# Two gated feed-forward stages around windowed multi-head attention, with layer norms

A Trainium2 kernel in raw Bass for eight cores, and a series of changes to it. Each change is traced through the code, then its result is given.

The kernel runs 18 row tiles of 128 tokens through a gated feed-forward stage, a windowed attention stage of 22 software-pipelined steps, and the last 16 of them through a second feed-forward stage. The tensor engine does the matmuls into PSUM, the scalar engine evicts many of them and takes exponentials, the vector engine does normalisation, mixing, rotation and residuals, gpsimd computes the reciprocal deviations and softmax shifts, and sync issues transposing DMAs and stores. Activations live in eight slots of `xs_sb` and go through `xscr` between stages. The attention tiles reuse the SBUF bytes of the feed-forward tiles. Ordering between engines comes from counted semaphores, with DMA completions counted in units of 16.

## The inputs

The reference program's inputs, by name, type and shape, before any split over the cores:

~~~text
L0_attn_hidden_states: float32 [4, 4096, 1024]
L0_attn_Wqkv_kernel: float32 [1024, 3072]
L0_attn_Wqkv_bias: float32 [3072]
L0_attn_Wo_kernel: float32 [1024, 1024]
L0_attn_Wo_bias: float32 [1024]
L0_attn_rope_cache: float32 [256, 32, 2]
L0_ffn_W_r: float32 [1024, 1024]
L0_ffn_W_k: float32 [1024, 1024]
L0_ffn_W_v: float32 [1024, 1024]
L0_ffn_mu_r: float32 [1024]
L0_ffn_mu_k: float32 [1024]
~~~

## The kernel

This version passes the check below. Parts that the changes do not touch are left out, as marked.

~~~python
import numpy as np
import ml_dtypes
import concourse.bass as bass
import concourse.mybir as mybir
from concourse.bass_utils import run_bass_kernel_spmd
from contextlib import ExitStack
F32 = mybir.dt.float32
F16 = mybir.dt.float16
BF16 = mybir.dt.bfloat16
AF = mybir.ActivationFunctionType
ALU = mybir.AluOpType
AX = mybir.AxisListType
AP = bass.AP
NH, HD, DM = 16, 64, 1024
NT = 18
FIRST, LAST = 2, 17
GROUPS = {1: [[0, 1], [2, 3, 4, 5], [6, 7, 8, 9], [10, 11, 12, 13], [14, 15, 16, 17]],
          3: [[2, 3], [4, 5, 6, 7], [8, 9, 10, 11], [12, 13, 14, 15], [16, 17]]}
BLOCKS = {1: ["k0", "r0", "k1", "v0", "r1", "v1", "k2", "r2", "v2", "k3", "r3", "v3", "k4", "r4", "v4"],
          3: ["k0", "r0", "v0", "k1", "r1", "v1", "k2", "r2", "v2", "k3", "r3", "v3", "k4", "r4", "v4"]}
PAIRS = {st: [(g, tl[2 * i:2 * i + 2], 256 * i) for g, tl in enumerate(GROUPS[st]) for i in range(len(tl) // 2)]
         for st in GROUPS}
PAIRS_TO = {st: [sum(1 for p in PAIRS[st] if p[0] <= g) for g in range(len(GROUPS[st]))] for st in GROUPS}
# ... lines 24 to 38 left out
UN, UK = units_of_ffn()
ORDER_KIND = {st: [None] * sum(1 for key in UN if key[0] == st) for st in GROUPS}
for _key, _n in UN.items():
    ORDER_KIND[_key[0]][_n] = (_key[1], UK[_key])
LN_LIST = [(1, t) for t in range(NT)] + [(2, t) for t in range(8)] + [(2, "H")] + [(2, t) for t in range(8, NT)]
LN_LIST += [(3, t) for t in range(FIRST, LAST + 1)]
LN = {key: n for n, key in enumerate(LN_LIST)}
PE_TRANSPOSED = 6
def tp_of(key):
    n = LN[key]
    if n < PE_TRANSPOSED:
        return "tev", n + 1
    if key == (2, "H"):
        return "hw", 16
    before = sum(1 for m in range(PE_TRANSPOSED, n + 1) if m % 2 == n % 2 and LN_LIST[m] != (2, "H"))
    return f"tp{n % 2}", 16 * before
def slot(ph, t):
    return t % 8 if ph == 1 else (t + 2) % 8
def slot_counts(plan):
    count, at = [0] * 8, {}
    for ph, t in plan:
        count[slot(ph, t)] += 16
        at[ph, t] = count[slot(ph, t)]
    return at
BY_POOL = [(2, t) for t in range(NT)] + [(3, t) for t in range(FIRST, FIRST + 8)]
LD = slot_counts([(1, t) for t in range(NT)] + [(3, t) for t in range(FIRST + 8, LAST + 1)])
LD.update(slot_counts(BY_POOL))
STO = slot_counts([(1, t) for t in range(NT)] + [(3, t) for t in range(FIRST, LAST + 1)])
STO.update(slot_counts([(2, t) for t in range(FIRST, LAST + 1)]))
def ld_sem(ph, t):
    return f"{'ldg' if (ph, t) in BY_POOL else 'ld'}{slot(ph, t)}"
def sto_sem(ph, t):
    return f"{'stg' if ph == 2 else 'sto'}{slot(ph, t)}"
STEPS = 22
# ... lines 73 to 98 left out
def kv_slot(t):
    return 5 if t == 1 else t % 5
def window(i):
    return [0, 1, 2] if i == 1 else [i - 1, i, i + 1 if i < LAST else 1]
def build_nc():
# ... lines 104 to 115 left out
    cs_d = dt("cs", [128, 2, 3, 64], F32, kind="ExternalInput").ap()
    ident_d = dt("identx", [128, 128], F16, kind="ExternalInput").ap()
    gates_d = dt("gates", [128, 3, 256], BF16, kind="ExternalInput").ap()
    bsel_d = dt("bsel", [128, 1], F32, kind="ExternalInput").ap()
    out_d = dt("out", [16 * 128, DM], F32, kind="ExternalOutput").ap()
    xscr = dt("xscr", [NT * 128, DM], F32).ap()
    nscr = dt("nscr", [NT + 1, 256], F32).ap()
    hscr = dt("hscr", [1, DM], F16).ap()
    st = ExitStack()
    sb = lambda n, s, d: st.enter_context(nc.sbuf_tensor(n, s, d))
    xs_sb = sb("xs_sb", [128, 8, DM], F32)
    wk_sb = sb("wk_sb", [128, 8, DM], F16)
    wr_sb = sb("wr_sb", [128, 8, DM], F16)
    wv_sb = sb("wv_sb", [128, 8, DM], F16)
    def shared(name, others):
        with ExitStack() as s0:
            tiles = [s0.enter_context(nc.sbuf_tensor(*o)) for o in others]
        return [sb(name, [128, 8, DM], F16)] + tiles
    wo_sb, th1 = shared("wo_sb", [("th1", [128, 4, DM], F32)])
    wq_sb, th3 = shared("wq_sb", [("th3", [128, 4, DM], F32)])
    wka_sb, xk30, xr30 = shared("wka_sb", [("xk30", [128, 8, 512], F16), ("xr30", [128, 8, 512], F16)])
    wva_sb, xk31, xr31 = shared("wva_sb", [("xk31", [128, 8, 512], F16), ("xr31", [128, 8, 512], F16)])
    FFN_W = dict(k=wk_sb, r=wr_sb, v=wv_sb)
    ATT_W = dict(q=wq_sb, k=wka_sb, v=wva_sb, o=wo_sb)
    ln_tm = sb("ln_tm", [128, 2, DM], F16)
    ident = sb("ident", [128, 128], F16)
    row0 = sb("row0", [128, 128], F16)
    gates_sb = sb("gates_sb", [128, 3, 256], BF16)
    mu_sb = sb("mu_sb", [128, 16], F32)
    negmu = sb("negmu", [128, 16], F32)
    bsel_sb = sb("bsel_sb", [128, 1], F32)
    bns = sb("bns", [128, 2, 12], F32)
    mv = sb("mv", [128, 4, 4], F32)
    consts = sb("consts", [128, 2], F32)
    hraw = sb("hraw", [128, 8], F16)
    hcol = sb("hcol", [128, 8], F16)
    knq = sb("knq", [128, NT + 1, 2], F32)
    nall = sb("nall", [128, 128, 2], F32)
    kq = sb("kq", [128, NT + 1, 2], F32)
    cb = sb("cb", [128, NT], F32)
    cbt = sb("cbt", [128, 2], F32)
    nrm = sb("nrm", [128, NH], F32)
    zs = sb("zs", [128, 2, 4], F32)
    rt = sb("rt", [128, 2, 3, 64], F16)
    ffn, att = {}, {}
    FFN_TILES = [("lnf", [128, 2, 8, 272], F16), ("d_fm", [128, 8, 256], F16), ("t_sb", [128, 2, 512], F32),
                 ("kf0", [128, 8, 512], F16), ("kf1", [128, 8, 512], F16),
                 ("xk0", [128, 8, 512], F16), ("xr0", [128, 8, 512], F16),
                 ("xk1", [128, 8, 512], F16), ("xr1", [128, 8, 512], F16)]
    ATT_TILES = [("ln2fm", [128, 2, 8, 128], F16), ("bqk", [128, 2 * DM], F16), ("k_tm", [128, DM], F16),
                 ("q_tm", [128, DM], F16), ("krot", [128, DM], F16), ("qrot", [128, DM], F16), ("t1", [128, DM], F16),
                 ("t2", [128, DM], F16), ("sqn", [128, DM], BF16), ("attn_tm", [128, 2, DM], F16),
                 ("probs", [128, 3, 768], BF16), ("attnfm", [128, 8, 128], F16), ("qT", [128, 4, 8, 128], F16),
                 ("kT", [128, 6, 8, 128], F16), ("vaug", [128, 6, NH * 65], F16),
                 ("bvt_sb", [128, 8], F16), ("bo16", [128, DM], F16)]
    with ExitStack() as s1:
        for n, s, d in FFN_TILES:
            ffn[n] = s1.enter_context(nc.sbuf_tensor(n, s, d))
    with ExitStack() as s2:
        for n, s, d in ATT_TILES:
            att[n] = s2.enter_context(nc.sbuf_tensor(n, s, d))
    pj = st.enter_context(nc.psum_tensor("pj", [128, 2, 512], F32))
    pv = st.enter_context(nc.psum_tensor("pv", [128, 2, 512], F32))
    sc = st.enter_context(nc.psum_tensor("sc", [128, 2, 1024], F32))
    def bank(st_, n):
        b = (n + (2 if st_ == 3 else 0)) % 8
        if b < 2:
            return pj[:, b, :]
        if b < 4:
            return pv[:, b - 2, :]
        return sc[:, (b - 4) // 2, 512 * (b % 2):512 * (b % 2) + 512]
    names = ["cst", "idn", "wk0", "wk1", "wr0", "wr1", "wv", "wq", "wka", "wva", "wo", "hw", "hr", "gb", "gc", "tpe", "tev",
             "tp0", "tp1", "stt", "rs", "ap", "dve", "pl", "pre", "hc"]
    names += [f"{n}{i}" for n in ("ld", "sto", "ldg", "stg") for i in range(8)]
    for stg in (1, 3):
        names += [f"{n}_{stg}" for n in ("pc", "mxk", "mxr", "mk", "mr", "mv", "ek", "er", "sq", "ev", "rd")]
    names += ["mu", "ea", "eo", "kb", "qb", "rk", "rq", "sqk", "sqq", "one", "kn", "qn", "nw", "nr", "kq", "cb", "zero",
              "tk", "tq", "ta", "score", "exp", "gate", "pvd", "nm"]
    S = {n: st.enter_context(nc.semaphore(n)) for n in names}
    xtile = lambda ph, t: xs_sb[:, slot(ph, t), :]
    xkb = {1: [ffn["xk0"], ffn["xk1"]], 3: [xk30, xk31]}
    xrb = {1: [ffn["xr0"], ffn["xr1"]], 3: [xr30, xr31]}
    thb = {1: th1, 3: th3}
    kfb = [ffn["kf0"], ffn["kf1"]]
    lnf, d_fm, t_sb = ffn["lnf"], ffn["d_fm"], ffn["t_sb"]
    bo_in = att["attn_tm"][0:1, 0, :]
    def gpsimd_program(g):
        own = [0]
        def step(inst):
            own[0] += 1
            return inst.then_inc(S["pl"], 1)
        def weights(dst, src, cols, sem, lo=0, n=DM):
            g.dma_start(dst[:, :, lo:lo + n],
                        AP(src.tensor, cols + lo, [[src.shape[1], 128], [128 * src.shape[1], 8], [1, n]])
                        ).then_inc(S[sem], 16)
        def rstd(n):
            s = n % 4
            g.wait_ge(S["stt"], n + 1)
            step(g.tensor_scalar(mv[:, s, 2:3], mv[:, s, 1:2], 1e-5, None, ALU.add))
            g.wait_ge(S["pl"], own[0])
            g.tensor_tensor(mv[:, s, 3:4], mv[:, s, 2:3], consts[:, 0:1], ALU.pow).then_inc(S["rs"], 1)
        def chunk(dst, src, cols, c, sem):
            g.dma_start(dst[:, c, :], AP(src.tensor, c * 128 * src.shape[1] + cols, [[src.shape[1], 128], [1, DM]])
                        ).then_inc(S[sem], 16)
        def load(ph, t):
            src = xscr[t * 128:(t + 1) * 128, :]
            g.dma_start(xtile(ph, t), src).then_inc(S[ld_sem(ph, t)], 16)
# ... lines 223 to 226 left out
        for n in range(2):
            rstd(n)
        weights(wk_sb, wk_d, 0, "wk1", 512, 512)
        for n in range(2, 4):
            rstd(n)
        weights(wr_sb, wr_d, 0, "wr0", 0, 512)
        weights(wr_sb, wr_d, 0, "wr1", 512, 512)
        weights(wv_sb, wv_d, 0, "wv")
        for n in range(4, 6):
            rstd(n)
        done = 0
        for gr in (2, 3, 4):
            for t in GROUPS[1][gr]:
                rstd(LN[1, t])
            g.wait_ge(S["pc_1"], PAIRS_TO[1][gr])
            upto = {2: 8, 3: 16, 4: 24}[gr]
            for c in range(done, upto):
                if c < 8:
                    chunk(wka_sb, wqkv_d, DM, c, "wka")
                elif c < 16:
                    chunk(wva_sb, wqkv_d, 2 * DM, c - 8, "wva")
                else:
                    chunk(wq_sb, wqkv_d, 0, c - 16, "wq")
            done = upto
        for t in range(4):
            g.wait_ge(S[sto_sem(1, t + 10)], STO[1, t + 10])
            g.wait_ge(S[sto_sem(1, t)], STO[1, t])
            load(2, t)
        for t in range(2):
            rstd(LN[2, t])
        g.wait_ge(S["mxr_1"], len(PAIRS[1]))
        g.dma_start(att["bqk"][:, :], AP(wqkvb_d.tensor, 0, [[0, 128], [1, 2 * DM]])).then_inc(S["gb"], 16)
        g.wait_ge(S["mk_1"], UK[1, "k", "all"])
        g.wait_ge(S["mr_1"], UK[1, "r", "all"])
        g.wait_ge(S["rd_1"], UK[1, "v", "all"])
        g.dma_start(bo_in, wob_d).then_inc(S["gc"], 16)
        g.dma_start(att["bvt_sb"][:, :], bvt_d).then_inc(S["gc"], 16)
        for t in range(4, 8):
            g.wait_ge(S[sto_sem(1, t + 10)], STO[1, t + 10])
            g.wait_ge(S[sto_sem(1, t)], STO[1, t])
            load(2, t)
        def stabiliser(i):
            a, b, c = window(i)
            g.wait_ge(S["kq"], i + 2)
            step(g.tensor_scalar(cbt[:, 0:1], kq[:, a, 0:1], kq[:, b, 0:1], kq[:, c, 0:1], ALU.max, ALU.max))
            g.wait_ge(S["pl"], own[0])
            step(g.tensor_tensor(cbt[:, 1:2], cbt[:, 0:1], kq[:, i + 1, 1:2], ALU.mult))
            g.wait_ge(S["pl"], own[0])
            step(g.tensor_tensor(cbt[:, 0:1], cbt[:, 1:2], consts[:, 1:2], ALU.pow))
            g.wait_ge(S["pl"], own[0])
            g.tensor_scalar(cb[:, i:i + 1], cbt[:, 0:1], -0.125, None, ALU.mult).then_inc(S["cb"], 1)
        for t in range(STEPS):
            if t >= 1 and t + 1 < NT:
                rstd(LN[2, t + 1])
            if FIRST <= t - 5 <= LAST:
                j = t - 5
                g.wait_ge(S["eo"], EO[t - 1, "o", 1])
                g.dma_start(xscr[j * 128:(j + 1) * 128, :], xtile(2, j)).then_inc(S[sto_sem(2, j)], 16)
            if t < 4:
                for c in (2 * t, 2 * t + 1):
                    chunk(wo_sb, wo_d, 0, c, "wo")
            if t == 4:
                g.wait_ge(S["ap"], LN[2, 0] + 1)
                load(2, 8)
            if t == 18:
                for u in (2, 3):
                    rstd(LN[3, u])
            if t == 19:
                for u in (4, 5):
                    rstd(LN[3, u])
            if 1 <= t - 2 <= LAST:
                stabiliser(t - 2)
            if 10 <= t + 3 < NT:
                g.wait_ge(S[sto_sem(2, t - 5)], STO[2, t - 5])
                load(2, t + 3)
            if t >= 15:
                g.wait_ge(S[sto_sem(2, t - 5)], STO[2, t - 5])
                g.wait_ge(S[sto_sem(2, t - 13)], STO[2, t - 13])
                load(3, t - 13)
            if t == 6:
                rstd(LN[2, "H"])
                g.wait_ge(S["ap"], LN[2, "H"] + 1)
                load(2, 9)
        g.wait_ge(S["eo"], EO[21, "o", 1])
        g.dma_start(xscr[LAST * 128:(LAST + 1) * 128, :], xtile(2, LAST)).then_inc(S[sto_sem(2, LAST)], 16)
        g.wait_ge(S[sto_sem(2, LAST)], STO[2, LAST])
        g.wait_ge(S[sto_sem(2, 9)], STO[2, 9])
        load(3, 9)
        for u in range(6, LAST + 1):
            rstd(LN[3, u])
        for sn in ("wk0", "wk1", "wr0", "wr1", "wv"):
            g.wait_ge(S[sn], 16)
        for sn in ("wq", "wka", "wva", "wo"):
            g.wait_ge(S[sn], 128)
    def sync_program(y):
        def load(ph, t):
            src = x0_d if ph == 1 else xscr
            y.dma_start(xtile(ph, t), src[t * 128:(t + 1) * 128, :]).then_inc(S[ld_sem(ph, t)], 16)
        def ffn_transpose(stg, t):
            p = next(i for i, pr in enumerate(PAIRS[stg]) if t in pr[1])
            o = 16 + 128 * PAIRS[stg][p][1].index(t)
            y.wait_ge(S["ap"], LN[stg, t] + 1)
            if p >= 2:
                y.wait_ge(S[f"mxr_{stg}"], p - 1)
                y.wait_ge(S[f"pc_{stg}"], p)
            y.dma_start(lnf[:, p % 2, :, o:o + 128], ln_tm[:, LN[stg, t] % 2, :], transpose=True
                        ).then_inc(S[tp_of((stg, t))[0]], 16)
        def ffn_store(stg, t):
            g = next(i for i, tl in enumerate(GROUPS[stg]) if t in tl)
            y.wait_ge(S[f"rd_{stg}"], UK[stg, "v", g, (GROUPS[stg][g].index(t), 1)] + 1)
            dst = xscr[t * 128:(t + 1) * 128, :] if stg == 1 else out_d[(t - FIRST) * 128:(t - FIRST + 1) * 128, :]
            y.dma_start(dst, xtile(stg, t)).then_inc(S[sto_sem(stg, t)], 16)
        def load_after_store(ph, t):
            y.wait_ge(S[sto_sem(ph, t - 8)], STO[ph, t - 8])
            if ph == 3:
                y.wait_ge(S[sto_sem(2, t)], STO[2, t])
            load(ph, t)
        def ffn_sync(stg):
            for g in range(len(GROUPS[stg])):
# ... lines 346 to 352 left out
                        ffn_transpose(stg, t)
                if stg == 1 and g == 3:
                    for t in range(2):
                        y.wait_ge(S["ap"], LN[2, t] + 1)
                        if t == 0:
                            y.wait_ge(S["mxr_1"], len(PAIRS[1]))
                        y.dma_start(att["ln2fm"][:, t % 2, :, :], ln_tm[:, LN[2, t] % 2, :], transpose=True
                                    ).then_inc(S[tp_of((2, t))[0]], 16)
        ffn_sync(1)
        for t in range(STEPS):
            if 1 <= t <= NT + 1:
                y.wait_ge(S["nw"], 16 * t)
                if t >= 2:
                    y.wait_ge(S["kq"], t - 1)
                y.dma_start(nall[:, :, :], AP(nscr.tensor, 256 * (t - 1), [[0, 128], [2, 128], [1, 2]])
                            ).then_inc(S["nr"], 16)
            if t >= 1 and t + 1 < NT:
                y.wait_ge(S["ap"], LN[2, t + 1] + 1)
                y.wait_ge(S["mu"], U2[t - 1, "v", 1] + 1)
                y.dma_start(att["ln2fm"][:, (t + 1) % 2, :, :], ln_tm[:, LN[2, t + 1] % 2, :], transpose=True
                            ).then_inc(S[tp_of((2, t + 1))[0]], 16)
            if 1 <= t - 4 <= LAST:
                i = t - 4
                y.wait_ge(S["nm"], 4 * i)
                if i >= 2:
                    y.wait_ge(S["mu"], U2[i + 3, "o", 1] + 1)
                y.dma_start(att["attnfm"][:, :, :], att["attn_tm"][:, i % 2, :], transpose=True
                            ).then_inc(S["ta"], 16)
            if t < NT:
                y.wait_ge(S["rk"], t + 1)
                if t >= 5:
                    y.wait_ge(S["score"], 8 * (t - 4))
                if t == 0:
                    y.wait_ge(S["mu"], 1)
                y.dma_start(att["kT"][:, kv_slot(t), :, :], att["krot"][:, :], transpose=True).then_inc(S["tk"], 16)
            if t <= NT:
                y.wait_ge(S["kn"], min(t + 1, NT))
                if t >= 2:
                    y.wait_ge(S["qn"], t - 1)
                y.dma_start(nscr[t:t + 1, :].rearrange("a (p b) -> (a p) b", b=2), knq[:, t, :]
                            ).then_inc(S["nw"], 16)
            if 1 <= t < NT:
                y.wait_ge(S["rq"], t)
                if t >= 5:
                    y.wait_ge(S["score"], 8 * (t - 4))
                y.dma_start(att["qT"][:, t % 4, :, :], att["qrot"][:, :], transpose=True).then_inc(S["tq"], 16)
            if t == 6:
                y.wait_ge(S["ap"], LN[2, "H"] + 1)
                y.dma_start(hscr, ln_tm[127:128, LN[2, "H"] % 2, :]).then_inc(S["hw"], 16)
            if t == 7:
                y.wait_ge(S["hw"], 16)
                y.dma_start(hraw[:, :], AP(hscr.tensor, 0, [[1, 128], [128, 8]]), allow_slow_non_contiguous=True
                            ).then_inc(S["hr"], 16)
            if t in (18, 19):
                for u in ((2, 3) if t == 18 else (4, 5)):
                    if u == 2:
                        y.wait_ge(S["tk"], 16 * NT)
                        y.wait_ge(S["tq"], 16 * (NT - 1))
                        y.wait_ge(S["mu"], U2[LAST, "v", 1] + 1)
                    ffn_transpose(3, u)
        for t in (6, 7):
            ffn_transpose(3, t)
        ffn_sync(3)
        for t in range(LAST - 7, LAST + 1):
            y.wait_ge(S[sto_sem(3, t)], STO[3, t])
    def transposed(a, t):
        p = t // 2
        a.wait_ge(S["tpe"], t + 1)
        if p == 2:
            a.wait_ge(S["mxr_1"], 1)
            a.wait_ge(S["pc_1"], 2)
        a.activation(lnf[:, p % 2, :, 16 + 128 * (t % 2):144 + 128 * (t % 2)],
                     sc[:, t % 2, :].rearrange("p (c n) -> p c n", c=8), AF.Copy).then_inc(S["tev"], 1)
    def ffn_act(a, stg):
        for b in BLOCKS[stg]:
            kind, g = b[0], int(b[1:])
            n = 128 * len(GROUPS[stg][g])
            if stg == 1 and b == "k0":
                for t in range(4):
                    transposed(a, t)
            if stg == 1 and b == "r0":
# ... lines 434 to 460 left out
    def scalar_program(a):
        def load(t):
            a.dma_start(xtile(1, t), x0_d[t * 128:(t + 1) * 128, :]).then_inc(S[ld_sem(1, t)], 16)
        load(0)
        load(1)
        a.dma_start(ident[:, :], ident_d).then_inc(S["idn"], 16)
        load(2)
        load(3)
        for o, i in ((mu_sb[:, :], mu_d), (bsel_sb[:, :], bsel_d), (gates_sb[:, :, :], gates_d)):
            a.dma_start(o, i).then_inc(S["cst"], 16)
        a.dma_start(t_sb[:, 0, 0:384], cs_d.rearrange("p a b d -> p (a b d)")).then_inc(S["cst"], 16)
        for t in range(4, 8):
            load(t)
        ffn_act(a, 1)
        for t in range(STEPS):
            i = t - 3
            for n in range(8):
                if 1 <= i <= LAST:
                    p = 8 * (i - 1) + n
                    a.wait_ge(S["score"], p + 1)
                    if n == 0:
                        a.wait_ge(S["cb"], i)
                    if p >= 3:
                        a.wait_ge(S["pvd"], p - 2)
                    a.activation(att["probs"][:, p % 3, :].rearrange("p (e k) -> p e k", e=2),
                                 AP(sc, (p % 2) * 1024, [[2048, 128], [512, 2], [1, 384]]), AF.Exp,
                                 bias=cb[:, i:i + 1], scale=0.125).then_inc(S["exp"], 1)
                un = units_of_step(t)
                u = un[n] if n < len(un) else None
                if u is not None and u[0] in "kqv":
# ... lines 491 to 494 left out
                    if name == "k":
                        if t >= 1:
                            a.wait_ge(S["rk"], t)
                            a.wait_ge(S["sqk"], t)
                        dst = att["k_tm"][:, 512 * js:512 * (js + 1)]
                    elif name == "q":
                        if t >= 2:
                            a.wait_ge(S["rq"], t - 1)
                            a.wait_ge(S["sqq"], t - 1)
                        dst = att["q_tm"][:, 512 * js:512 * (js + 1)]
                    else:
                        if t == 0:
# ... lines 507 to 511 left out
                if n == 3 and t < NT:
                    a.wait_ge(S["kb"], t + 1)
                    if t >= 2:
                        a.wait_ge(S["qn"], t - 1)
                    a.activation(att["sqn"][:, :], att["k_tm"][:, :], AF.Square).then_inc(S["sqk"], 1)
                if n == 5 and 1 <= t < NT:
                    a.wait_ge(S["qb"], t)
                    a.wait_ge(S["kn"], t + 1)
                    a.activation(att["sqn"][:, :], att["q_tm"][:, :], AF.Square).then_inc(S["sqq"], 1)
        ffn_act(a, 3)
    own = [0]
    def step(inst):
        own[0] += 1
        return inst.then_inc(S["dve"], 1)
    def stats(v, key):
        n = LN[key]
        ph, t = key
        if t == "H":
            v.wait_ge(S["eo"], EO[5, "o", 1])
            x = xtile(2, 1)
        else:
            v.wait_ge(S[ld_sem(ph, t)], LD[ph, t])
            x = xtile(ph, t)
        for h in range(2):
            step(v.bn_stats(bns[:, n % 2, 6 * h:6 * h + 6], x[:, 512 * h:512 * (h + 1)]))
        v.wait_ge(S["dve"], own[0])
        v.bn_aggr(mv[:, n % 4, 0:2], bns[:, n % 2, :]).then_inc(S["stt"], 1)
    def apply(v, key):
        n = LN[key]
        x = xtile(2, 1) if key[1] == "H" else xtile(*key)
        v.wait_ge(S["rs"], n + 1)
        if n >= 2:
            sem, val = tp_of(LN_LIST[n - 2])
            v.wait_ge(S[sem], val)
        v.tensor_scalar(ln_tm[:, n % 2, :], x, mv[:, n % 4, 0:1], mv[:, n % 4, 3:4], ALU.subtract, ALU.mult
                        ).then_inc(S["ap"], 1)
    def mix_delta(v, stg, p):
# ... lines 549 to 552 left out
        for t in tl:
            sem, val = tp_of((stg, t))
            v.wait_ge(S[sem], val)
        if stg == 1 and p == 0:
            v.memset(col, 0.0).then_inc(S["pc_1"], 1)
# ... lines 558 to 582 left out
    def mix(v, stg, p):
        mix_delta(v, stg, p)
        mix_part(v, stg, p, "k", 0, 8)
        mix_part(v, stg, p, "r", 0, 8)
    def norm_pair(v, stg, a, b):
        stats(v, (stg, a))
        stats(v, (stg, b))
        apply(v, (stg, a))
        apply(v, (stg, b))
    def v_block(v, stg, g):
        n = len(GROUPS[stg][g])
        def residual(i, js):
            u = UK[stg, "v", g, (i, js)]
            x = xtile(stg, GROUPS[stg][g][i])[:, 512 * js:512 * (js + 1)]
            v.wait_ge(S[f"ev_{stg}"], u + 1)
            v.scalar_tensor_tensor(x, t_sb[:, u % 2, :], 0.25, x, ALU.mult, ALU.add).then_inc(S[f"rd_{stg}"], 1)
# ... lines 599 to 613 left out
    def ffn_groups(v, stg):
        G = GROUPS[stg]
        for g in range(len(G)):
            v_block(v, stg, g)
            if g + 2 < len(G):
                tl = G[g + 2]
                for i in range(0, len(tl), 2):
                    norm_pair(v, stg, tl[i], tl[i + 1])
                for i in range(len(tl) // 2):
                    mix(v, stg, PAIRS_TO[stg][g + 1] + i)
            if stg == 1 and g == 3:
                norm_pair(v, 2, 0, 1)
    def vector_program(v):
# ... lines 627 to 648 left out
        def gate(i, n):
            p = 8 * (i - 1) + n
            gi = 1 if i == FIRST else (2 if i == LAST else 0)
            edge = AP(att["probs"], (p % 3) * 768, [[3 * 768, 128], [256, 2], [384, 2], [1, 128]])
            msk = AP(gates_sb, gi * 256, [[768, 128], [128, 2], [0, 2], [1, 128]])
            v.wait_ge(S["exp"], p + 1)
            v.tensor_tensor(edge, edge, msk, ALU.mult).then_inc(S["gate"], 1)
        def norm(i, r):
            q = 4 * (i - 1) + r
            src = lambda off, w: AP(pv, (q % 2) * 512 + off, [[1024, 128], [65, 4], [1, w]])
            v.wait_ge(S["pvd"], 8 * (i - 1) + 2 * r + 2)
            step(v.tensor_scalar(zs[:, 0, :], src(64, 1), 1e-30, None, ALU.max))
            v.wait_ge(S["dve"], own[0])
            step(v.reciprocal(zs[:, 1, :], zs[:, 0, :]))
            v.wait_ge(S["dve"], own[0])
            if r == 0 and i >= 3:
                v.wait_ge(S["ta"], 16 * (i - 2))
            v.tensor_tensor(AP(att["attn_tm"], (i % 2) * DM + 256 * r, [[2 * DM, 128], [64, 4], [1, 64]]), src(0, 64),
                            AP(zs, 4, [[8, 128], [1, 4], [0, 64]]), ALU.mult).then_inc(S["nm"], 1)
        heads = lambda tl, off: AP(tl, off, [[DM, 128], [128, 8], [64, 2], [1, 64]])
        swapped = lambda tl: AP(tl, 32, [[DM, 128], [64, 16], [-32, 2], [1, 32]])
        halves = lambda tl: AP(tl, 0, [[DM, 128], [64, 16], [32, 2], [1, 32]])
        def rope_products(t, src):
            par = 2 if t == 1 else t % 2
            step(v.tensor_tensor(heads(att["t1"], 0), heads(src, 0),
                                 AP(rt, par * 64, [[384, 128], [0, 8], [0, 2], [1, 64]]), ALU.mult))
            step(v.tensor_tensor(halves(att["t2"]), swapped(src),
                                 AP(rt, 192 + par * 64, [[384, 128], [0, 16], [32, 2], [1, 32]]), ALU.mult))
        def k_bias(t):
            v.wait_ge(S["ea"], EA[t, "k", 1])
            if t == 0:
                v.wait_ge(S["gb"], 16)
            v.tensor_tensor(att["k_tm"][:, :], att["k_tm"][:, :], att["bqk"][:, DM:2 * DM], ALU.add
                            ).then_inc(S["kb"], 1)
        def k_rope_a(t):
            v.wait_ge(S["kb"], t + 1)
            rope_products(t, att["k_tm"])
        def k_rope_b(t):
            v.wait_ge(S["dve"], own[0])
            if t >= 1:
                v.wait_ge(S["tk"], 16 * t)
            v.tensor_tensor(att["krot"][:, :], att["t1"][:, :], att["t2"][:, :], ALU.add).then_inc(S["rk"], 1)
        def q_bias(t):
            v.wait_ge(S["ea"], EA[t, "q", 1])
            v.tensor_tensor(att["q_tm"][:, :], att["q_tm"][:, :], att["bqk"][:, 0:DM], ALU.add
                            ).then_inc(S["qb"], 1)
        def q_rope_a(t):
            v.wait_ge(S["qb"], t)
            rope_products(t, att["q_tm"])
        def q_rope_b(t):
            v.wait_ge(S["dve"], own[0])
            if t >= 2:
                v.wait_ge(S["tq"], 16 * (t - 1))
            v.tensor_tensor(att["qrot"][:, :], att["t1"][:, :], att["t2"][:, :], ALU.add).then_inc(S["rq"], 1)
        def max_norm(src, dst, sem, ready, val):
            v.wait_ge(S[ready], val)
            step(v.tensor_reduce(nrm[:, :], src[:, :].rearrange("p (h d) -> p h d", h=NH), AX.X, ALU.add))
            v.wait_ge(S["dve"], own[0])
            v.tensor_reduce(dst, nrm[:, :], AX.X, ALU.max).then_inc(S[sem], 1)
        def spread_norms(t):
            v.wait_ge(S["nr"], 16 * (t + 1))
            v.tensor_reduce(kq[:, t, :], nall[:, :, :].rearrange("p k b -> p b k"), AX.X, ALU.max
                            ).then_inc(S["kq"], 1)
        def out_half(t, js):
            h = slice(512 * js, 512 * (js + 1))
            if t == 4:
                v.wait_ge(S["gc"], 32)
                v.wait_ge(S["mu"], U2[t, "b", js] + 1)
                v.tensor_tensor(att["bo16"][0:1, h], pj[0:1, U2[t, "b", js] % 2, :], bo_in[:, h], ALU.add
                                ).then_inc(S["eo"], 1)
            elif 1 <= t - 4 <= LAST:
                x = xtile(2, t - 4)[:, h]
                v.wait_ge(S["mu"], U2[t, "o", js] + 1)
                v.tensor_tensor(x, pj[:, U2[t, "o", js] % 2, :], x, ALU.add).then_inc(S["eo"], 1)
        def attended(i):
            return 1 <= i <= LAST
        for t in range(STEPS):
# ... lines 726 to 763 left out
                gate(i, 4)
                norm(i, 0)
            if t < NT:
                max_norm(att["sqn"], knq[:, t, 0:1], "kn", "sqk", t + 1)
            if 1 <= t < NT:
                q_bias(t)
            if t == 19:
                apply(v, (3, 4))
                apply(v, (3, 5))
            if attended(i):
                gate(i, 5)
            if 1 <= t <= NT + 1:
                spread_norms(t - 1)
            if 1 <= t < NT:
                q_rope_a(t)
            if t == 19:
                mix_part(v, 3, 0, "k", 0, 4)
            if t == 20:
                mix_delta(v, 3, 1)
            if attended(i):
                gate(i, 6)
                norm(i, 1)
            if 1 <= t < NT:
                q_rope_b(t)
            if t == 19:
                mix_part(v, 3, 0, "k", 4, 8)
            out_half(t, 0)
            if attended(i):
                gate(i, 7)
            if 1 <= t < NT:
                max_norm(att["sqn"], knq[:, t + 1, 1:2], "qn", "sqq", t)
            out_half(t, 1)
            if t == 6:
                stats(v, (2, "H"))
                apply(v, (2, "H"))
            if t == 9:
                v.wait_ge(S["hr"], 16)
                v.tensor_scalar(AP(hcol, 0, [[8, 128], [1, 8], [1, 1]]),
                                AP(hraw, 0, [[8, 128], [1, 8], [1, 1]]),
                                bsel_sb[:, 0:1], None, ALU.mult).then_inc(S["hc"], 1)
        mix_part(v, 3, 1, "k", 0, 8)
        norm_pair(v, 3, 6, 7)
        mix_part(v, 3, 1, "r", 0, 8)
        mix(v, 3, 2)
        ffn_groups(v, 3)
    def transpose(t, i):
        t.wait_ge(S["ap"], i + 1)
        if i == 0:
            t.wait_ge(S["idn"], 16)
        if i >= 2:
            t.wait_ge(S["tev"], i - 1)
        for c in range(8):
            last = t.matmul(sc[:, i % 2, 128 * c:128 * (c + 1)], ln_tm[:, i % 2, 128 * c:128 * (c + 1)], ident[:, :],
                            start=True, stop=True)
        last.then_inc(S["tpe"], 1)
    def ffn_pe(t, stg):
        for b in BLOCKS[stg]:
            kind, g = b[0], int(b[1:])
            tl = GROUPS[stg][g]
            n = 128 * len(tl)
            subs = range(8) if kind == "k" else [(i, js) for i in range(len(tl)) for js in range(2)]
            if stg == 1 and b == "k0":
                for i in range(4):
                    transpose(t, i)
            if stg == 1 and b == "r0":
                t.wait_ge(S["ek_1"], 8)
                for i in range(4, PE_TRANSPOSED):
                    transpose(t, i)
            for s in subs:
                u = UN[stg, kind, g, s]
                first = s in (0, (0, 0))
                if kind == "k" and first:
# ... lines 836 to 870 left out
    def tensor_program(t):
        ffn_pe(t, 1)
        def scores(i, n):
            p = 8 * (i - 1) + n
            if n == 0:
                t.wait_ge(S["tk"], 16 * min(i + 2, NT))
                t.wait_ge(S["tq"], 16 * i)
            if p >= 2:
                t.wait_ge(S["exp"], p - 1)
            for ci, w in enumerate(window(i)):
                for e in range(2):
                    h = slice(64 * e, 64 * e + 64)
                    last = t.matmul(sc[:, p % 2, 512 * e + 128 * ci:512 * e + 128 * (ci + 1)],
                                    att["kT"][h, kv_slot(w), n, :], att["qT"][h, i % 4, n, :], start=True, stop=True)
            last.then_inc(S["score"], 1)
        def values(i, n):
            p = 8 * (i - 1) + n
# ... lines 888 to 893 left out
            for e in range(2):
                h = 2 * n + e
                for ci, w in enumerate(window(i)):
                    last = t.matmul(pv[:, q % 2, 65 * (h % 4):65 * (h % 4) + 65],
                                    att["probs"][:, p % 3, 384 * e + 128 * ci:384 * e + 128 * (ci + 1)],
                                    att["vaug"][:, kv_slot(w), 65 * h:65 * h + 65],
                                    start=(ci == 0), stop=(ci == 2))
            last.then_inc(S["pvd"], 1)
        def unit(s, name, js):
# ... lines 903 to 908 left out
            if name == "k" and js == 0:
                sem, val = tp_of((2, s))
                t.wait_ge(S[sem], val)
            if name == "b" and js == 0:
                t.wait_ge(S["wo"], 128)
# ... lines 914 to 925 left out
            for c in range(8):
# ... lines 927 to 930 left out
                elif name == "o":
                    if c == 0:
                        t.matmul(ps, row0[:, :], att["bo16"][:, cols], start=True, stop=False)
                    last = t.matmul(ps, att["attnfm"][:, c, :], wo_sb[:, c, cols],
                                    start=False, stop=(c == 7))
                else:
                    last = t.matmul(ps, att["ln2fm"][:, s % 2, c, :], ATT_W[name][:, c, cols],
                                    start=(c == 0), stop=(c == 7))
            last.then_inc(S["mu"], 1)
# ... lines 940 to 952 left out
        def _(t):
            tensor_program(t)
        @block.vector
        def _(v):
            vector_program(v)
        @block.scalar
        def _(a):
            scalar_program(a)
        @block.gpsimd
        def _(g):
            gpsimd_program(g)
        @block.sync
        def _(y):
            sync_program(y)
# ... lines 967 to 1016 left out
_NC_CACHE = None
def kernel(**inputs):
    global _NC_CACHE
    in_maps = host_prep(inputs)
    if _NC_CACHE is None:
        _NC_CACHE = build_nc()
    res = run_bass_kernel_spmd(_NC_CACHE, in_maps, core_ids=list(range(8)))
    out = np.empty((4, 4096, DM), np.float32)
    for core in range(8):
        b, h = core // 2, core % 2
        out[b, h * 2048:(h + 1) * 2048] = res.results[core]["out"]
    return out
~~~

## The check

Each version is built for the chip and then run in the instruction-level simulator with its race detector on. The run must end, and the outputs must be finite and agree with the reference within bounds. A version can fail by a data race (a PSUM bank conflict among them), a semaphore race, a deadlock, NaN or inf, wrong values, a read of memory that it has not written, or a refusal by the build. The simulator fills memory that was never written with NaN and refuses most reads of bytes that still belong to an earlier tile.

## Change 1, to the kernel above

~~~diff
--- before.py
+++ after.py
@@ -276,14 +276,20 @@
             g.wait_ge(S["pl"], own[0])
             g.tensor_scalar(cb[:, i:i + 1], cbt[:, 0:1], -0.125, None, ALU.mult).then_inc(S["cb"], 1)
         for t in range(STEPS):
-            if t >= 1 and t + 1 < NT:
-                rstd(LN[2, t + 1])
+            if t == 6:
+                rstd(LN[2, "H"])
+            if t + 2 < NT:
+                rstd(LN[2, t + 2])
+            if t < 4:
+                g.wait_ge(S[sto_sem(1, t + 14)], STO[1, t + 14])
+                g.wait_ge(S[sto_sem(1, t + 4)], STO[1, t + 4])
+                load(2, t + 4)
             if FIRST <= t - 5 <= LAST:
                 j = t - 5
                 g.wait_ge(S["eo"], EO[t - 1, "o", 1])
                 g.dma_start(xscr[j * 128:(j + 1) * 128, :], xtile(2, j)).then_inc(S[sto_sem(2, j)], 16)
-            if t < 4:
-                for c in (2 * t, 2 * t + 1):
+            if 1 <= t <= 4:
+                for c in (2 * t - 2, 2 * t - 1):
                     chunk(wo_sb, wo_d, 0, c, "wo")
             if t == 4:
                 g.wait_ge(S["ap"], LN[2, 0] + 1)
~~~

In the step loop of `gpsimd_program`, the change runs phase-2 `rstd` calls one step earlier, adds an `rstd` for `(2, "H")` and loads of tiles 4 to 7, and delays the `wo` chunks one step. Two things are to be checked: whether `rs` counts each `LN` entry once and in order for `apply`, and whether each `load(2, t)` writes its `xs_sb` slot only when that slot is free.

Ahead of the loop `rstd` runs for `(2, 0)` and `(2, 1)`. In the loop `rstd(LN[2, t + 2])` covers tiles 2 to 17, and the new `rstd(LN[2, "H"])` precedes `(2, 8)`, as in `LN_LIST`. The old `rstd(LN[2, "H"])` still stands near the end of step 6. It brings `rs` to 29 with only entries 0 to 27 done, so `apply` of `(2, 9)`, index 28, passes too early. This fault begins in step 6.

The loop `for t in range(4, 8)` has already issued `load(2, 4)` after the same store waits, and step 0 issues it again. Both write slot 6 of `xs_sb` and add 16 to `ldg6`. In between gpsimd waits for `stt` of tile 2, for its own `pl` and for store counts, never for `ldg6`.

The Trainium skill's page "DMA: Bandwidth & Descriptors" says that a later descriptor may finish its write before an earlier one. The bytes are equal, but `ldg6` now counts tile 4 twice, and `LD[2, 12]`, 32, is met without tile 12. The unordered writes of `xs_sb` in step 0 are the first fault: a data race.

Verdict: it fails with a data race.

Result: the version failed with a data race.

~~~text
RaceCondition: Single-core race (core 0)
WRITE(xs_sb) without proper synchronization with prior op WRITE(xs_sb) that updates ldg6 to 16, but this WRITE only waited on ldg6 >= 0. Both are SDMA packets (numbered per (queue, engine) ring, over the whole run, in the order their producers registered them): prior is packets on SWDGE queue 0 (qPoolDynamic) engines 0,1,2,3,4,5,6,7,8,9,10,11,12,13,14,15 (#36 on engine 0); current is packets on SWDGE queue 0 (qPoolDynamic) engines 0,1,2,3,4,5,6,7,8,9,10,11,12,13,14,15 (#40 on engine 0): same ring (engine 0), but no packet from #36 up to (not including) #40 carries DMB or WB, and a bit on the l [cut]
[cut]
~~~

## Change 2, to the kernel above

~~~diff
--- before.py
+++ after.py
@@ -796,8 +796,9 @@
             if t == 6:
                 stats(v, (2, "H"))
                 apply(v, (2, "H"))
-            if t == 9:
-                v.wait_ge(S["hr"], 16)
+            if t == 7:
+                sem, val = tp_of((2, "H"))
+                v.wait_ge(S[sem], val)
                 v.tensor_scalar(AP(hcol, 0, [[8, 128], [1, 8], [1, 1]]),
                                 AP(hraw, 0, [[8, 128], [1, 8], [1, 1]]),
                                 bsel_sb[:, 0:1], None, ALU.mult).then_inc(S["hc"], 1)
~~~

The change moves the `tensor_scalar` that computes `hcol` from step 9 to step 7 of the vector loop and makes it wait on `hw` in place of `hr`. Two things are to be checked: whether the `hw` count can be reached without later work from the vector engine, and whether the load into `hraw` is complete when `tensor_scalar` reads it.

`tp_of((2, "H"))` returns `"hw", 16`. Sync adds those 16 with the `hscr` store of its step 6, once `ap` is at `LN[2, "H"] + 1`, 27, which `apply` supplies near the end of the vector engine's step 6. The moved instruction stands at the end of step 7, after `spread_norms(6)`. That call needs `nr` at 112, from the `nall` load that sync issues in step 7, behind the `hscr` store. The store is already issued by then, and `hw` reaches 16 without later vector work.

`hraw` is written by a different DMA. In step 7 sync waits for `hw` at 16, then issues the load into `hraw`, which adds 16 to `hr`. So `hw` at 16 is the condition for starting that load, while `hr` at 16 says that it has landed.

The `tensor_scalar` now waits on `hw` alone. One count releases both the load and its reader, and no wait on `hr` stands between them. The vector engine can read `hraw` before its bytes arrive: a data race.

Verdict: it fails with a data race.

Result: the version failed with a data race.

~~~text
RaceCondition: Single-core race (core 0)
READ(hraw) without proper synchronization with prior op WRITE(hraw) that updates hr to 16, but this READ only waited on hr >= 0. The prior op is SDMA packets on HWDGE queue of SP (qSPDynamicHW) engines 0,1,2,3,4,5,6,7,8,9,10,11,12,13,14,15 (#83 on engine 0).
Prior Instruction I-10002 :  SP DMACopy out=[dt.float16@hraw_set:[[8, 128], [1, 8], [1, 1]]] in=[dt.float16@hscr_set:[[1, 128], [128, 8], [1, 1]]] queue=qSPDynamicHW mode=Copy oob_is_err=True cce_op=AluOpType.bypass single_packet=False ant_dge_precooked=True  update:S[hr]+=16
[cut]
~~~

## Change 3, to the kernel above

~~~diff
--- before.py
+++ after.py
@@ -385,6 +385,11 @@
                 if t == 0:
                     y.wait_ge(S["mu"], 1)
                 y.dma_start(att["kT"][:, kv_slot(t), :, :], att["krot"][:, :], transpose=True).then_inc(S["tk"], 16)
+            if 1 <= t < NT:
+                y.wait_ge(S["rq"], t)
+                if t >= 5:
+                    y.wait_ge(S["score"], 8 * (t - 4))
+                y.dma_start(att["qT"][:, t % 4, :, :], att["qrot"][:, :], transpose=True).then_inc(S["tq"], 16)
             if t <= NT:
                 y.wait_ge(S["kn"], min(t + 1, NT))
                 if t >= 2:
~~~

The change adds a `qrot`-to-`qT` transpose, with its waits and its `tq` increment, ahead of the `nscr` store in `sync_program`, and keeps the transpose that follows the store. Two things are to be checked: whether the `tq` counts awaited by `scores` and `q_rope_b` match the transposes then finished, and whether no transpose overlaps a rewrite of `qrot` or a read of its `qT` slot.

`tq` now grows by 32 in each step from 1 to 17, while `scores(i, 0)` still waits for `16 * i` and `q_rope_b(t)` for `16 * (t - 1)`. `q_rope_b(2)` waits for 16, one transpose of step 1 out of two. `q_rope_b(3)` waits for 32, which step 1 supplies alone, whether or not the transposes of step 2 have finished reading `qrot`. The counts no longer match the finished work, and `qrot` can be rewritten under a transpose.

In step 1 both transposes write `qT` slot 1. Between them sync waits for `kn` at 2, issues the `nscr` store and finds `rq` already at 1; it does not wait for `tq`. The Trainium skill's page "DMA: Bandwidth & Descriptors" gives no write order to two DMAs on one queue without a completion wait.

This is met before any rewrite of `qrot`: `q_rope_b(2)` follows `spread_norms(1)`, whose `nall` load sync issues in step 2. The two unordered writes of `qT` are a data race.

Verdict: it fails with a data race.

Result: the version failed with a data race.

~~~text
RaceCondition: Single-core race (core 0)
WRITE(qT) without proper synchronization with prior op WRITE(qT) that updates tq to 16, but this WRITE only waited on tq >= 0. Both are SDMA packets (numbered per (queue, engine) ring, over the whole run, in the order their producers registered them): prior is packets on HWDGE queue of SP (qSPDynamicHW) engines 0,1,2,3,4,5,6,7,8,9,10,11,12,13,14,15 (#47 on engine 0); current is packets on HWDGE queue of SP (qSPDynamicHW) engines 0,1,2,3,4,5,6,7,8,9,10,11,12,13,14,15 (#49 on engine 0): the two DMAs spray these bytes over their engines differently (or the simulator does not know which engine mov [cut]
[cut]
~~~
